# A change to a kernel

A Trainium2 kernel in Tile for eight cores. Each change is traced through the code before it is run; then its result is given, and at the end why.

## The inputs

From the reference program:

~~~python
kernel_name = 'mk_decoder_preln_d1_seqx_r4_b06325'
~~~

The reference program's inputs, by name, type and shape, before any split over the cores:

~~~text
x: bfloat16 [2, 512, 1024]
ctx_4096: bfloat16 [2, 1024, 1024]
L0_attn_Wq: bfloat16 [1024, 1024]
L0_attn_Wk: bfloat16 [1024, 1024]
L0_attn_Wv: bfloat16 [1024, 1024]
L0_attn_Wo: bfloat16 [1024, 1024]
L0_xattn_x1_scale: bfloat16 [1]
L0_xattn_x1_zp: bfloat16 [1]
L0_xattn_x2_scale: bfloat16 [1]
L0_xattn_x2_zp: bfloat16 [1]
L0_ffn_gate_w: bfloat16 [2752, 1024]
L0_ffn_up_w: bfloat16 [2752, 1024]
L0_ffn_down_w: bfloat16 [1024, 2752]
L0_ffn_gate_a: bfloat16 [16, 1024]
L0_ffn_gate_b: bfloat16 [2752, 16]
L0_ffn_up_a: bfloat16 [16, 1024]
L0_ffn_up_b: bfloat16 [2752, 16]
L0_ffn_down_a: bfloat16 [16, 2752]
L0_ffn_down_b: bfloat16 [1024, 16]
~~~

## The kernel

This version passes the check below.

~~~python
import math
import numpy as np
import concourse.bass as bass
import concourse.tile as tile
from concourse import mybir
F32 = mybir.dt.float32
BF = mybir.dt.bfloat16
U8 = mybir.dt.uint8
ALU = mybir.AluOpType
ACTF = mybir.ActivationFunctionType
AX = mybir.AxisListType
GROUPS = [list(range(8))]
EPS = 1e-5
SCALE = 1.0 / math.sqrt(32.0)
HT = [(128 * t, 128) for t in range(9)] + [(1152, 96), (1248, 128)]
def input_shard_spec():
    hg = ("core_b", "hbm")
    return {
        "x": ("core_a", None, None),
        "ctx_4096": ("core_a", None, None),
        "L0_attn_Wq": (hg, None),
        "L0_attn_Wk": (hg, None),
        "L0_attn_Wv": (hg, None),
        "L0_ffn_gate_w": ("hbm", None),
        "L0_ffn_up_w": ("hbm", None),
        "L0_ffn_down_w": (None, "hbm"),
        "L0_ffn_gate_b": ("hbm", None),
        "L0_ffn_up_b": ("hbm", None),
        "L0_ffn_down_a": (None, "hbm"),
    }
def _tables():
    inv = 1.0 / 10000.0 ** (np.arange(0, 32, 2, dtype=np.float64) / 32)
    fr = np.arange(512, dtype=np.float64)[:, None] * inv[None, :]
    emb = np.concatenate([fr, fr], axis=-1)
    cos = np.tile(np.cos(emb).T, (4, 1)).astype(np.float32)
    sin = np.tile(np.sin(emb).T, (4, 1)).astype(np.float32)
    rotT = np.zeros((128, 128), np.float32)
    for h in range(4):
        for j in range(16):
            rotT[32 * h + 16 + j, 32 * h + j] = -1.0
            rotT[32 * h + j, 32 * h + 16 + j] = 1.0
    return (
        np.concatenate([cos, sin], axis=1),
        np.concatenate([rotT, np.eye(128, dtype=np.float32)], axis=1).astype(mybir.dt.np(BF)),
    )
def kernel(tc, ins, outs):
    nc = tc.nc
    out = outs[0]
    x, ctx = ins["x"], ins["ctx_4096"]
    cs_np, ri_np = _tables()
    cs_tab = nc.inline_tensor(cs_np, name="cs_tab")
    ri_tab = nc.inline_tensor(ri_np, name="ri_tab")
    pid_sp = nc.sync.partition_id()
    pid_v = nc.vector.partition_id()
    with (
        tc.sbuf_pool(name="keep", bufs=1) as keep,
        tc.sbuf_pool(name="small", bufs=1) as small,
    ):
        woT = keep.tile([128, 8, 1024], BF, name="woT")
        cq = keep.tile([128, 8, 1024], BF, name="cq")
        gT = keep.tile([128, 8, 1376], BF, name="gT")
        uT = keep.tile([128, 8, 1376], BF, name="uT")
        dT = keep.tile([128, 11, 1024], BF, name="dT")
        aT = keep.tile([128, 8, 128], BF, name="aT")
        daT = keep.tile([128, 11, 128], BF, name="daT")
        bT = keep.tile([128, 1376], BF, name="bT")
        dbT = keep.tile([128, 1024], BF, name="dbT")
        tabs = keep.tile([128, 1024], F32, name="tabs")
        ri = keep.tile([128, 256], BF, name="ri")
        rotT, ident = ri[:, 0:128], ri[:, 128:256]
        ones = keep.tile([128, 32], BF, name="ones")
        epst = keep.tile([128, 1], F32, name="epst")
        xown = keep.tile([128, 1024], BF, name="xown")
        qsc = keep.tile([128, 4], F32, name="qsc")
        qscb = keep.tile([128, 4], BF, name="qscb")
        att = tc.sbuf_pool(name="att", bufs=1)
        with (
            att as ap,
            tc.psum_pool(name="ps1", bufs=2) as ps,
            tc.psum_pool(name="psacc", bufs=1) as psacc,
        ):
            xr = ap.tile([128, 4, 1024], BF, name="xr")
            xnT = ap.tile([128, 8, 512], BF, name="xnT")
            wT = {n: ap.tile([128, 8, 256], BF, name="w" + n) for n in "qkv"}
            nc.scalar.preload_act_table_set("natural_log_exp_and_others")
            for t in range(4):
                nc.sync.dma_start(out=xr[:, t, :], in_=x[0, 128 * t : 128 * t + 128, :])
            nc.gpsimd.dma_start(out=ri[:], in_=ri_tab[:, :])
            nc.gpsimd.dma_start(out=tabs[:], in_=cs_tab[:, :])
            for n, lo in (("q", 0), ("k", 0), ("v", None), ("q", 128), ("k", 128)):
                w = ins["L0_attn_W" + n]
                if lo is None:
                    nc.sync.dma_start_transpose(out=wT[n][:], in_=w[:, :])
                else:
                    nc.sync.dma_start_transpose(
                        out=wT[n][:, :, lo : lo + 128], in_=w[lo : lo + 128, :]
                    )
            nc.vector.memset(ones[:], 1.0)
            nc.vector.memset(epst[:], EPS)
            gbn = ap.tile([128, 11, 128], BF, name="gbn")
            dbn = ap.tile([128, 8, 128], BF, name="dbn")
            nc.gpsimd.memset(gbn[:].bitcast(F32), 0.0)
            nc.gpsimd.memset(dbn[:].bitcast(F32), 0.0)
            nc.gpsimd.memset(aT[:].bitcast(F32), 0.0)
            nc.gpsimd.memset(daT[:].bitcast(F32), 0.0)
            for i, n in enumerate(("x1_scale", "x1_zp", "x2_scale", "x2_zp")):
                nc.gpsimd.dma_start(
                    out=qscb[:, i : i + 1],
                    in_=ins["L0_xattn_" + n][None, :].broadcast_to([128, 1]),
                )
            cr = ap.tile([128, 8, 1024], BF, name="cr")
            for t in range(4):
                nc.sync.dma_start(
                    out=cr[:, 2 * t : 2 * t + 2, :],
                    in_=ctx[0, 256 * t : 256 * t + 256, :].rearrange("(c p) f -> p c f", p=128),
                )
            nc.sync.dma_start(out=xown[:], in_=x[0, bass.ds((pid_sp % 4) * 128, 128), :])
            nc.sync.dma_start_transpose(out=woT[:], in_=ins["L0_attn_Wo"][:, :])
            gw, uw, dw = (ins[f"L0_ffn_{n}_w"] for n in ("gate", "up", "down"))
            WCH = ((0, 384), (384, 768), (768, 1152), (1152, 1376))
            def load_gu(lo, hi):
                nc.sync.dma_start_transpose(out=gT[:, :, lo:hi], in_=gw[lo:hi, :])
                nc.sync.dma_start_transpose(out=uT[:, :, lo:hi], in_=uw[lo:hi, :])
            load_gu(*WCH[0])
            for off, n in ((0, "gate"), (32, "up")):
                b = ins[f"L0_ffn_{n}_b"]
                nc.gpsimd.dma_start(
                    out=gbn[:, 0:9, off : off + 16],
                    in_=b[0:1152, :].rearrange("(t p) r -> p t r", p=128),
                )
                nc.gpsimd.dma_start(out=gbn[0:96, 9, off : off + 16], in_=b[1152:1248, :])
                nc.gpsimd.dma_start(out=gbn[:, 10, off : off + 16], in_=b[1248:1376, :])
            nc.gpsimd.dma_start(
                out=dbn[:, :, 0:16], in_=ins["L0_ffn_down_b"].rearrange("(t p) r -> p t r", p=128)
            )
            cos, sin = tabs[:, 0:512], tabs[:, 512:1024]
            st = ap.tile([128, 4, 2, 6], F32, name="st")
            mv = ap.tile([128, 4, 2], F32, name="mv")
            rs = ap.tile([128, 4], F32, name="rs")
            nm = ap.tile([128, 4], F32, name="nm")
            for t in range(4):
                for c in range(2):
                    nc.vector.bn_stats(st[:, t, c, :], xr[:, t, 512 * c : 512 * c + 512])
                nc.vector.bn_aggr(mv[:, t, :], st[:, t, :, :])
                nc.scalar.activation(rs[:, t : t + 1], mv[:, t, 1:2], ACTF.Ln, bias=epst[:])
                nc.scalar.activation(rs[:, t : t + 1], rs[:, t : t + 1], ACTF.Exp, scale=-0.5)
                nc.vector.scalar_tensor_tensor(
                    nm[:, t : t + 1], mv[:, t, 0:1], -1.0, rs[:, t : t + 1], op0=ALU.mult, op1=ALU.mult
                )
                xn = ap.tile([128, 1024], BF, name="xn", bufs=2)
                nc.scalar.activation(
                    xn[:], xr[:, t, :], ACTF.Identity, bias=nm[:, t : t + 1], scale=rs[:, t : t + 1]
                )
                tp = ps.tile([128, 8, 128], BF, name="tp", tag="a")
                for k in range(8):
                    nc.tensor.transpose(tp[:, k, :], xn[:, 128 * k : 128 * k + 128], ident)
                nc.vector.tensor_copy(xnT[:, :, 128 * t : 128 * t + 128], tp[:])
            qk = {}
            v = ap.tile([128, 4, 256], BF, name="v")
            def proj(n, g):
                p = ps.tile([128, 512], F32, name="pqk", tag="a")
                def mm(k0, k1):
                    for k in range(k0, k1):
                        nc.tensor.matmul(
                            p[:], lhsT=wT[n][:, k, 128 * g : 128 * g + 128], rhs=xnT[:, k, :],
                            start=(k == 0), stop=(k == 7),
                        )
                def fin():
                    raw = ap.tile([128, 512], BF, name="raw", bufs=2)
                    nc.scalar.copy(raw[:], p[:])
                    r = ps.tile([128, 512], F32, name="prot", tag="a")
                    nc.tensor.matmul(r[:], lhsT=rotT, rhs=raw[:], start=True, stop=True)
                    t1 = ap.tile([128, 512], BF, name="t1", bufs=2)
                    t2 = ap.tile([128, 512], BF, name="t2", bufs=2)
                    nc.vector.tensor_tensor(t1[:], p[:], cos, op=ALU.mult)
                    nc.vector.tensor_tensor(t2[:], r[:], sin, op=ALU.mult)
                    o = ap.tile([128, 512], BF, name=f"o{n}{g}")
                    nc.vector.tensor_tensor(o[:], t1[:], t2[:], op=ALU.add)
                    qk[n, g] = o
                return [lambda: mm(0, 4), lambda: (mm(4, 8), fin())]
            def vproj(t):
                p = ps.tile([128, 256], F32, name="pv", tag="a")
                for k in range(8):
                    nc.tensor.matmul(
                        p[:], lhsT=xnT[:, k, 128 * t : 128 * t + 128], rhs=wT["v"][:, k, :],
                        start=(k == 0), stop=(k == 7),
                    )
                nc.vector.tensor_copy(v[:, t, :], p[:])
            send = keep.tile([128, 8, 2, 128], BF, name="send")
            es, acc = {}, {}
            def score(g, kc, half):
                if half == 0:
                    es[g, kc] = ap.tile([128, 4, 512], BF, name="es", bufs=3)
                s = ps.tile([128, 2, 512], F32, name="s", tag="s")
                for j in range(2):
                    h = 2 * half + j
                    nc.tensor.matmul(
                        s[:, j, :],
                        lhsT=qk["k", g][32 * h : 32 * h + 32, 128 * kc : 128 * kc + 128],
                        rhs=qk["q", g][32 * h : 32 * h + 32, :],
                        start=True, stop=True,
                    )
                nc.scalar.activation(
                    es[g, kc][:, 2 * half : 2 * half + 2, :], s[:], ACTF.Exp, scale=SCALE
                )
            def weigh(g, kc):
                if kc == 0:
                    acc[g] = (
                        psacc.tile([128, 512], F32, name="av"),
                        psacc.tile([128, 512], F32, name="den"),
                    )
                av, den = acc[g]
                for h in range(4):
                    nc.tensor.matmul(
                        av[32 * h : 32 * h + 32, :],
                        lhsT=v[:, kc, 128 * g + 32 * h : 128 * g + 32 * h + 32],
                        rhs=es[g, kc][:, h, :], start=(kc == 0), stop=(kc == 3),
                    )
                for h in range(4):
                    nc.tensor.matmul(
                        den[32 * h : 32 * h + 32, :], lhsT=ones[:, 0:32],
                        rhs=es[g, kc][:, h, :], start=(kc == 0), stop=(kc == 3),
                    )
                if kc == 3:
                    rden = ap.tile([128, 512], F32, name="rden", bufs=2)
                    nc.scalar.activation(rden[:], den[:], ACTF.Ln)
                    nc.scalar.activation(rden[:], rden[:], ACTF.Exp, scale=-1.0)
                    for b in range(2):
                        nc.vector.tensor_tensor(
                            send[:, 4 * b : 4 * b + 4, g, :],
                            av[:].rearrange("p (s t) -> p s t", s=4),
                            rden[:].rearrange("p (s t) -> p s t", s=4), op=ALU.mult,
                        )
            for f in proj("q", 0) + proj("k", 0):
                f()
            steps = [(g, kc, half) for g in range(2) for kc in range(4) for half in range(2)]
            fill = {1: [lambda t=t: vproj(t) for t in range(4)]}
            pq = {}
            def lazy(n, i):
                if n not in pq:
                    pq[n] = proj(n, 1)
                pq[n][i]()
            fill[3] = [lambda: lazy("q", 0)]
            fill[4] = [lambda: lazy("q", 1)]
            fill[5] = [lambda: lazy("k", 0)]
            fill[6] = [lambda: lazy("k", 1)]
            for i, st_ in enumerate(steps):
                score(*st_)
                for f in fill.get(i, ()):
                    f()
                if i >= 3 and i % 2 == 1:
                    weigh(*steps[i - 2][:2])
            weigh(1, 3)
            for t0 in range(0, 11, 8):
                p = ps.tile([128, 8, 128], BF, name="pb", tag="a")
                for t in range(t0, min(11, t0 + 8)):
                    lo, n = HT[t]
                    nc.tensor.transpose(p[:, t - t0, 0:n], gbn[0:n, t, :], ident[0:n, 0:n])
                if t0 == 0:
                    nc.vector.tensor_copy(bT[:, 0:1024], p[:].rearrange("p t f -> p (t f)"))
                else:
                    nc.vector.tensor_copy(bT[:, 1024:1152], p[:, 0, :])
                    nc.vector.tensor_copy(bT[:, 1152:1248], p[:, 1, 0:96])
                    nc.vector.tensor_copy(bT[:, 1248:1376], p[:, 2, :])
            p = ps.tile([128, 8, 128], BF, name="pdb", tag="a")
            for t in range(8):
                nc.tensor.transpose(p[:, t, :], dbn[:, t, :], ident)
            nc.vector.tensor_copy(dbT[:], p[:].rearrange("p t f -> p (t f)"))
            nc.vector.tensor_copy(qsc[:], qscb[:])
            inv = keep.tile([128, 2], F32, name="inv")
            nc.vector.reciprocal(inv[:, 0:1], qsc[:, 0:1])
            nc.vector.reciprocal(inv[:, 1:2], qsc[:, 2:3])
            nz = keep.tile([128, 2], F32, name="nz")
            nc.vector.tensor_scalar(nz[:, 0:1], qsc[:, 1:2], -1.0, None, op0=ALU.mult)
            nc.vector.tensor_scalar(nz[:, 1:2], qsc[:, 3:4], -1.0, None, op0=ALU.mult)
            ss = keep.tile([128, 1], F32, name="ss")
            nc.vector.tensor_tensor(ss[:], qsc[:, 0:1], qsc[:, 2:3], op=ALU.mult)
            for t in range(8):
                u = ap.tile([128, 1024], U8, name="cu", bufs=2)
                nc.gpsimd.tensor_scalar(u[:], cr[:, t, :], inv[:, 1:2], qsc[:, 3:4], op0=ALU.mult, op1=ALU.add)
                nc.gpsimd.tensor_scalar(cq[:, t, :], u[:], 1.0, nz[:, 1:2], op0=ALU.mult, op1=ALU.add)
        with (
            tc.sbuf_pool(name="mid", bufs=1) as mp,
            tc.psum_pool(name="ps2", bufs=2) as ps,
        ):
            recv = keep.tile([128, 8, 256], BF, name="recv")
            with tc.collective(replica_groups=GROUPS, shared_outs=[recv[:]], sems=1) as cc:
                (sem,) = cc.sems
                n = cc.remote_dma_broadcast_einops(
                    recv[:], send[:].rearrange("p s g t -> p s (g t)"), remote_sem=sem,
                    rearrange="R p S f -> S p R f",
                )
                cc.wait_inc(sem, n, acquire=[recv[:]])
            at = mp.tile([128, 1024], BF, name="at")
            nc.vector.tensor_copy(
                at[:], recv[:].rearrange("p r f -> p (r f)")[:, bass.ds((pid_v // 4) * 1024, 1024)]
            )
            nc.sync.dma_start_transpose(out=aT[:, :, 0:16], in_=ins["L0_ffn_gate_a"][:, :])
            nc.sync.dma_start_transpose(out=aT[:, :, 32:48], in_=ins["L0_ffn_up_a"][:, :])
            for ch in WCH[1:]:
                load_gu(*ch)
            x1 = mp.tile([128, 1024], F32, name="x1")
            x2 = mp.tile([128, 1024], F32, name="x2")
            st2 = mp.tile([128, 2, 2, 6], F32, name="st2")
            mv2 = mp.tile([128, 2, 2], F32, name="mv2")
            rs2 = mp.tile([128, 2], F32, name="rs2")
            def norm(i, src):
                for c in range(2):
                    nc.vector.bn_stats(st2[:, i, c, :], src[:, 512 * c : 512 * c + 512])
                nc.vector.bn_aggr(mv2[:, i, :], st2[:, i, :, :])
                nc.scalar.activation(rs2[:, i : i + 1], mv2[:, i, 1:2], ACTF.Ln, bias=epst[:])
                nc.scalar.activation(rs2[:, i : i + 1], rs2[:, i : i + 1], ACTF.Exp, scale=-0.5)
            for c in range(2):
                p = ps.tile([128, 512], F32, name="pm", tag="a")
                for k in range(8):
                    nc.tensor.matmul(
                        p[:], lhsT=at[:, 128 * k : 128 * k + 128], rhs=woT[:, k, 512 * c : 512 * c + 512],
                        start=(k == 0), stop=(k == 7),
                    )
                nc.vector.tensor_tensor(
                    x1[:, 512 * c : 512 * c + 512], p[:], xown[:, 512 * c : 512 * c + 512], op=ALU.add
                )
            norm(0, x1)
            q1 = mp.tile([128, 1024], BF, name="q1")
            rsi = mp.tile([128, 1], F32, name="rsi")
            nc.vector.tensor_tensor(rsi[:], rs2[:, 0:1], inv[:, 0:1], op=ALU.mult)
            bi = mp.tile([128, 1], F32, name="bi")
            nc.vector.scalar_tensor_tensor(
                bi[:], mv2[:, 0, 0:1], rsi[:], qsc[:, 1:2], op0=ALU.mult, op1=ALU.subtract
            )
            nc.vector.tensor_scalar(bi[:], bi[:], -1.0, None, op0=ALU.mult)
            f = mp.tile([128, 1024], U8, name="f")
            nc.vector.tensor_scalar(f[:], x1[:], rsi[:], bi[:], op0=ALU.mult, op1=ALU.add)
            nc.vector.tensor_scalar(q1[:], f[:], 1.0, nz[:, 0:1], op0=ALU.mult, op1=ALU.add)
            def transposed(src, dst):
                p = ps.tile([128, 8, 128], BF, name="ptr", tag="a")
                for k in range(8):
                    nc.tensor.transpose(p[:, k, :], src[:, 128 * k : 128 * k + 128], ident)
                nc.vector.tensor_copy(dst, p[:])
            q1T = mp.tile([128, 8, 128], BF, name="q1T")
            transposed(q1, q1T[:])
            for c in range(2):
                p = ps.tile([128, 512], F32, name="pm", tag="a")
                for k in range(8):
                    nc.tensor.matmul(
                        p[:], lhsT=q1T[:, k, :], rhs=cq[:, k, 512 * c : 512 * c + 512],
                        start=(k == 0), stop=(k == 7),
                    )
                nc.vector.scalar_tensor_tensor(
                    x2[:, 512 * c : 512 * c + 512], p[:], ss[:], x1[:, 512 * c : 512 * c + 512],
                    op0=ALU.mult, op1=ALU.add,
                )
            norm(1, x2)
            h = mp.tile([128, 1024], BF, name="h")
            nc.vector.tensor_scalar(
                h[:], x2[:], mv2[:, 1, 0:1], rs2[:, 1:2], op0=ALU.subtract, op1=ALU.mult
            )
            hT = mp.tile([128, 8, 128], BF, name="hT")
            nc.scalar.preload_act_table(ACTF.Silu)
            transposed(h, hT[:])
            hall = mp.tile([128, 8, 1024], BF, name="hall")
            with tc.collective(replica_groups=GROUPS, shared_outs=[hall[:]], sems=1) as cc:
                (sem,) = cc.sems
                n = cc.remote_dma_broadcast_einops(
                    hall[:], hT[:].rearrange("p k t -> p (k t)"), remote_sem=sem, repeat="R p f -> S p R f",
                )
                cc.wait_inc(sem, n, acquire=[hall[:]])
            mate = (pid_v // 2) * 2 + (1 - (pid_v % 2))
            hT2 = mp.tile([128, 8, 128], BF, name="hT2")
            nc.vector.tensor_copy(
                hT2[:].rearrange("p k t -> p (k t)"),
                hall[:].rearrange("p r f -> p (r f)")[:, bass.ds(mate * 1024, 1024)],
            )
            nc.sync.dma_start_transpose(out=daT[:, 0:10, 0:16], in_=ins["L0_ffn_down_a"][:, 0:1280])
            nc.sync.dma_start_transpose(out=daT[:, 10:11, 0:16], in_=ins["L0_ffn_down_a"][:, 1248:1376])
            nc.sync.dma_start_transpose(out=dT[:, 0:10, :], in_=dw[:, 0:1280])
            nc.sync.dma_start_transpose(out=dT[:, 10:11, :], in_=dw[:, 1248:1376])
            def gate_up(hx, name):
                hid = mp.tile([128, 11, 128], BF, name="hid" + name)
                tp = ps.tile([128, 128], F32, name="tlp", tag="a")
                for k in range(8):
                    nc.tensor.matmul(tp[:], lhsT=aT[:, k, :], rhs=hx[:, k, :], start=(k == 0), stop=(k == 7))
                tl = mp.tile([128, 2, 128], BF, name="tl" + name)
                nc.vector.memset(tl[:], 0.0)
                nc.vector.tensor_copy(tl[0:16, 0, :], tp[0:16, :])
                nc.vector.tensor_copy(tl[32:48, 1, :], tp[32:48, :])
                for t0 in range(0, 11, 4):
                    tiles = HT[t0 : t0 + 4]
                    gp = ps.tile([128, 4, 128], F32, name="gp", tag="g")
                    up = ps.tile([128, 4, 128], F32, name="up", tag="u")
                    for i, (lo, m) in enumerate(tiles):
                        for w, p, r0 in ((gT, gp, 0), (uT, up, 1)):
                            for k in range(8):
                                nc.tensor.matmul(
                                    p[0:m, i, :], lhsT=w[:, k, lo : lo + m], rhs=hx[:, k, :],
                                    start=(k == 0), stop=False,
                                )
                            nc.tensor.matmul(
                                p[0:m, i, :], lhsT=bT[:, lo : lo + m], rhs=tl[:, r0, :],
                                start=False, stop=True,
                            )
                    sg = mp.tile([128, 4, 128], F32, name="sg", bufs=2)
                    full = [(0, len(tiles), 128)] if t0 < 8 else [(0, 1, 128), (1, 2, 96), (2, 3, 128)]
                    for a, b, m in full:
                        nc.scalar.activation(sg[0:m, a:b, :], gp[0:m, a:b, :], ACTF.Silu)
                        nc.vector.tensor_tensor(
                            hid[0:m, t0 + a : t0 + b, :], up[0:m, a:b, :], sg[0:m, a:b, :], op=ALU.mult
                        )
                return hid
            hid_o = gate_up(hT, "o")
            hid_m = gate_up(hT2, "m")
            def down(hid, name, width, done):
                tp = ps.tile([128, 128], F32, name="dlp", tag="a")
                for t, (lo, m) in enumerate(HT):
                    nc.tensor.matmul(tp[:], lhsT=daT[0:m, t, :], rhs=hid[0:m, t, :], start=(t == 0), stop=(t == 10))
                dl = mp.tile([128, 128], BF, name="dl" + name)
                nc.vector.tensor_copy(dl[:], tp[:])
                for c in range(1024 // width):
                    sl = slice(width * c, width * c + width)
                    p = ps.tile([128, width], F32, name="pd", tag="d")
                    for t, (lo, m) in enumerate(HT):
                        nc.tensor.matmul(
                            p[:], lhsT=hid[0:m, t, :], rhs=dT[0:m, t, sl], start=(t == 0), stop=False,
                        )
                    nc.tensor.matmul(p[:], lhsT=dl[:], rhs=dbT[:, sl], start=False, stop=True)
                    done(c, sl, p)
            pall = [mp.tile([128, 8, 512], BF, name=f"pall{c}") for c in range(2)]
            yall = [mp.tile([128, 8, 256], BF, name=f"yall{c}") for c in range(4)]
            with tc.collective(
                replica_groups=GROUPS, shared_outs=[t[:] for t in pall + yall], sems=6
            ) as cc:
                def mate_done(c, sl, p):
                    part = mp.tile([128, 512], BF, name=f"part{c}")
                    nc.scalar.copy(part[:], p[:])
                    n = cc.remote_dma_broadcast_einops(
                        pall[c][:], part[:], remote_sem=cc.sems[c], repeat="R p f -> S p R f",
                    )
                    cc.wait_inc(cc.sems[c], n, acquire=[pall[c][:]])
                    nc.vector.tensor_tensor(
                        x2[:, sl], x2[:, sl],
                        pall[c][:].rearrange("p r f -> p (r f)")[:, bass.ds(mate * 512, 512)],
                        op=ALU.add,
                    )
                down(hid_m, "m", 512, mate_done)
                def own_done(c, sl, p):
                    y = mp.tile([128, 256], BF, name=f"y{c}")
                    nc.vector.tensor_tensor(y[:], p[:], x2[:, sl], op=ALU.add)
                    n = cc.remote_dma_broadcast_einops(
                        yall[c][:], y[:], remote_sem=cc.sems[2 + c], repeat="R p f -> S p R f",
                    )
                    cc.wait_inc(cc.sems[2 + c], n, acquire=[yall[c][:]])
                    nc.sync.dma_start(
                        out=out.rearrange("b (s p) f -> p (b s) f", p=128)[:, :, sl], in_=yall[c][:]
                    )
                down(hid_o, "o", 256, own_done)
~~~

## The check

Each version is built for the chip and then run in the instruction-level simulator with its race detector on. The run must end, and the outputs must be finite and agree with the reference within bounds. A version can fail by a data race, a semaphore race, a deadlock, NaN or inf, wrong values, a read of memory that it has not written, or a refusal by the build. The simulator fills memory that was never written with NaN and refuses most reads of bytes that still belong to an earlier tile. Tile gives a tile its slot at its first write; tiles of one tag take their slots in the order in which the code first writes them, while other ready work may be reordered; a deadlock over slots is found when the kernel is built.

## Change 1, to the kernel above

~~~diff
--- before.py
+++ after.py
@@ -50,11 +50,11 @@
     cs_np, ri_np = _tables()
     cs_tab = nc.inline_tensor(cs_np, name="cs_tab")
     ri_tab = nc.inline_tensor(ri_np, name="ri_tab")
-    pid_sp = nc.sync.partition_id()
+    ENG = mybir.EngineType
     pid_v = nc.vector.partition_id()
     with (
         tc.sbuf_pool(name="keep", bufs=1) as keep,
-        tc.sbuf_pool(name="small", bufs=1) as small,
+        tc.manual_schedule(engines={ENG.PE, ENG.Activation, ENG.SP}),
     ):
         woT = keep.tile([128, 8, 1024], BF, name="woT")
         cq = keep.tile([128, 8, 1024], BF, name="cq")
@@ -86,8 +86,10 @@
             for t in range(4):
                 nc.sync.dma_start(out=xr[:, t, :], in_=x[0, 128 * t : 128 * t + 128, :])
             nc.gpsimd.dma_start(out=ri[:], in_=ri_tab[:, :])
-            nc.gpsimd.dma_start(out=tabs[:], in_=cs_tab[:, :])
-            for n, lo in (("q", 0), ("k", 0), ("v", None), ("q", 128), ("k", 128)):
+            for n, lo in (("q", 0), ("k", 0), ("t", 0), ("v", None), ("q", 128), ("k", 128)):
+                if n == "t":
+                    nc.sync.dma_start(out=tabs[:], in_=cs_tab[:, :])
+                    continue
                 w = ins["L0_attn_W" + n]
                 if lo is None:
                     nc.sync.dma_start_transpose(out=wT[n][:], in_=w[:, :])
@@ -97,8 +99,8 @@
                     )
             nc.vector.memset(ones[:], 1.0)
             nc.vector.memset(epst[:], EPS)
-            gbn = ap.tile([128, 11, 128], BF, name="gbn")
-            dbn = ap.tile([128, 8, 128], BF, name="dbn")
+            gbn = keep.tile([128, 11, 128], BF, name="gbn")
+            dbn = keep.tile([128, 8, 128], BF, name="dbn")
             nc.gpsimd.memset(gbn[:].bitcast(F32), 0.0)
             nc.gpsimd.memset(dbn[:].bitcast(F32), 0.0)
             nc.gpsimd.memset(aT[:].bitcast(F32), 0.0)
@@ -108,12 +110,12 @@
                     out=qscb[:, i : i + 1],
                     in_=ins["L0_xattn_" + n][None, :].broadcast_to([128, 1]),
                 )
-            cr = ap.tile([128, 8, 1024], BF, name="cr")
             for t in range(4):
                 nc.sync.dma_start(
-                    out=cr[:, 2 * t : 2 * t + 2, :],
+                    out=cq[:, 2 * t : 2 * t + 2, :],
                     in_=ctx[0, 256 * t : 256 * t + 256, :].rearrange("(c p) f -> p c f", p=128),
                 )
+            pid_sp = nc.sync.partition_id()
             nc.sync.dma_start(out=xown[:], in_=x[0, bass.ds((pid_sp % 4) * 128, 128), :])
             nc.sync.dma_start_transpose(out=woT[:], in_=ins["L0_attn_Wo"][:, :])
             gw, uw, dw = (ins[f"L0_ffn_{n}_w"] for n in ("gate", "up", "down"))
@@ -137,26 +139,43 @@
             st = ap.tile([128, 4, 2, 6], F32, name="st")
             mv = ap.tile([128, 4, 2], F32, name="mv")
             rs = ap.tile([128, 4], F32, name="rs")
-            nm = ap.tile([128, 4], F32, name="nm")
-            for t in range(4):
+            qk = {}
+            v = ap.tile([128, 4, 256], BF, name="v")
+            def ln1(t):
                 for c in range(2):
                     nc.vector.bn_stats(st[:, t, c, :], xr[:, t, 512 * c : 512 * c + 512])
                 nc.vector.bn_aggr(mv[:, t, :], st[:, t, :, :])
                 nc.scalar.activation(rs[:, t : t + 1], mv[:, t, 1:2], ACTF.Ln, bias=epst[:])
                 nc.scalar.activation(rs[:, t : t + 1], rs[:, t : t + 1], ACTF.Exp, scale=-0.5)
-                nc.vector.scalar_tensor_tensor(
-                    nm[:, t : t + 1], mv[:, t, 0:1], -1.0, rs[:, t : t + 1], op0=ALU.mult, op1=ALU.mult
-                )
                 xn = ap.tile([128, 1024], BF, name="xn", bufs=2)
-                nc.scalar.activation(
-                    xn[:], xr[:, t, :], ACTF.Identity, bias=nm[:, t : t + 1], scale=rs[:, t : t + 1]
-                )
+                nc.vector.tensor_scalar(
+                    xn[:], xr[:, t, :], mv[:, t, 0:1], rs[:, t : t + 1], op0=ALU.subtract, op1=ALU.mult
+                )
+                return xn
+            def flip(t, xn):
                 tp = ps.tile([128, 8, 128], BF, name="tp", tag="a")
                 for k in range(8):
                     nc.tensor.transpose(tp[:, k, :], xn[:, 128 * k : 128 * k + 128], ident)
-                nc.vector.tensor_copy(xnT[:, :, 128 * t : 128 * t + 128], tp[:])
-            qk = {}
-            v = ap.tile([128, 4, 256], BF, name="v")
+                nc.scalar.copy(xnT[:, :, 128 * t : 128 * t + 128], tp[:])
+            qk0 = ps.tile([128, 2, 512], F32, name="qk0", tag="s")
+            def proj0(t):
+                for i, n in enumerate("qk"):
+                    for k in range(8):
+                        nc.tensor.matmul(
+                            qk0[:, i, 128 * t : 128 * t + 128], lhsT=wT[n][:, k, 0:128],
+                            rhs=xnT[:, k, 128 * t : 128 * t + 128], start=(k == 0), stop=(k == 7),
+                        )
+            def fin(n, g, p, r):
+                raw = ap.tile([128, 512], BF, name="raw", bufs=2)
+                nc.scalar.copy(raw[:], p)
+                nc.tensor.matmul(r, lhsT=rotT, rhs=raw[:], start=True, stop=True)
+                t1 = ap.tile([128, 512], BF, name="t1", bufs=2)
+                t2 = ap.tile([128, 512], BF, name="t2", bufs=2)
+                nc.vector.tensor_tensor(t1[:], p, cos, op=ALU.mult)
+                nc.vector.tensor_tensor(t2[:], r, sin, op=ALU.mult)
+                o = ap.tile([128, 512], BF, name=f"o{n}{g}")
+                nc.vector.tensor_tensor(o[:], t1[:], t2[:], op=ALU.add)
+                qk[n, g] = o
             def proj(n, g):
                 p = ps.tile([128, 512], F32, name="pqk", tag="a")
                 def mm(k0, k1):
@@ -165,19 +184,11 @@
                             p[:], lhsT=wT[n][:, k, 128 * g : 128 * g + 128], rhs=xnT[:, k, :],
                             start=(k == 0), stop=(k == 7),
                         )
-                def fin():
-                    raw = ap.tile([128, 512], BF, name="raw", bufs=2)
-                    nc.scalar.copy(raw[:], p[:])
+                def last():
+                    mm(4, 8)
                     r = ps.tile([128, 512], F32, name="prot", tag="a")
-                    nc.tensor.matmul(r[:], lhsT=rotT, rhs=raw[:], start=True, stop=True)
-                    t1 = ap.tile([128, 512], BF, name="t1", bufs=2)
-                    t2 = ap.tile([128, 512], BF, name="t2", bufs=2)
-                    nc.vector.tensor_tensor(t1[:], p[:], cos, op=ALU.mult)
-                    nc.vector.tensor_tensor(t2[:], r[:], sin, op=ALU.mult)
-                    o = ap.tile([128, 512], BF, name=f"o{n}{g}")
-                    nc.vector.tensor_tensor(o[:], t1[:], t2[:], op=ALU.add)
-                    qk[n, g] = o
-                return [lambda: mm(0, 4), lambda: (mm(4, 8), fin())]
+                    fin(n, g, p[:], r[:])
+                return [lambda: mm(0, 4), last]
             def vproj(t):
                 p = ps.tile([128, 256], F32, name="pv", tag="a")
                 for k in range(8):
@@ -186,6 +197,16 @@
                         start=(k == 0), stop=(k == 7),
                     )
                 nc.vector.tensor_copy(v[:, t, :], p[:])
+            flip(0, ln1(0))
+            for t in range(1, 4):
+                flip(t, ln1(t))
+                proj0(t - 1)
+            proj0(3)
+            rot0 = ps.tile([128, 2, 512], F32, name="rot0", tag="s")
+            fin("q", 0, qk0[:, 0, :], rot0[:, 0, :])
+            fin("k", 0, qk0[:, 1, :], rot0[:, 1, :])
+            vproj(0)
+            vproj(1)
             send = keep.tile([128, 8, 2, 128], BF, name="send")
             es, acc = {}, {}
             def score(g, kc, half):
@@ -231,10 +252,8 @@
                             av[:].rearrange("p (s t) -> p s t", s=4),
                             rden[:].rearrange("p (s t) -> p s t", s=4), op=ALU.mult,
                         )
-            for f in proj("q", 0) + proj("k", 0):
-                f()
             steps = [(g, kc, half) for g in range(2) for kc in range(4) for half in range(2)]
-            fill = {1: [lambda t=t: vproj(t) for t in range(4)]}
+            fill = {0: [lambda: vproj(2)], 1: [lambda: vproj(3)]}
             pq = {}
             def lazy(n, i):
                 if n not in pq:
@@ -251,21 +270,6 @@
                 if i >= 3 and i % 2 == 1:
                     weigh(*steps[i - 2][:2])
             weigh(1, 3)
-            for t0 in range(0, 11, 8):
-                p = ps.tile([128, 8, 128], BF, name="pb", tag="a")
-                for t in range(t0, min(11, t0 + 8)):
-                    lo, n = HT[t]
-                    nc.tensor.transpose(p[:, t - t0, 0:n], gbn[0:n, t, :], ident[0:n, 0:n])
-                if t0 == 0:
-                    nc.vector.tensor_copy(bT[:, 0:1024], p[:].rearrange("p t f -> p (t f)"))
-                else:
-                    nc.vector.tensor_copy(bT[:, 1024:1152], p[:, 0, :])
-                    nc.vector.tensor_copy(bT[:, 1152:1248], p[:, 1, 0:96])
-                    nc.vector.tensor_copy(bT[:, 1248:1376], p[:, 2, :])
-            p = ps.tile([128, 8, 128], BF, name="pdb", tag="a")
-            for t in range(8):
-                nc.tensor.transpose(p[:, t, :], dbn[:, t, :], ident)
-            nc.vector.tensor_copy(dbT[:], p[:].rearrange("p t f -> p (t f)"))
             nc.vector.tensor_copy(qsc[:], qscb[:])
             inv = keep.tile([128, 2], F32, name="inv")
             nc.vector.reciprocal(inv[:, 0:1], qsc[:, 0:1])
@@ -277,7 +281,7 @@
             nc.vector.tensor_tensor(ss[:], qsc[:, 0:1], qsc[:, 2:3], op=ALU.mult)
             for t in range(8):
                 u = ap.tile([128, 1024], U8, name="cu", bufs=2)
-                nc.gpsimd.tensor_scalar(u[:], cr[:, t, :], inv[:, 1:2], qsc[:, 3:4], op0=ALU.mult, op1=ALU.add)
+                nc.gpsimd.tensor_scalar(u[:], cq[:, t, :], inv[:, 1:2], qsc[:, 3:4], op0=ALU.mult, op1=ALU.add)
                 nc.gpsimd.tensor_scalar(cq[:, t, :], u[:], 1.0, nz[:, 1:2], op0=ALU.mult, op1=ALU.add)
         with (
             tc.sbuf_pool(name="mid", bufs=1) as mp,
@@ -291,6 +295,24 @@
                     rearrange="R p S f -> S p R f",
                 )
                 cc.wait_inc(sem, n, acquire=[recv[:]])
+            for t0 in range(0, 11, 8):
+                p = ps.tile([128, 8, 128], BF, name="pb", tag="g")
+                for t in range(t0, min(11, t0 + 8)):
+                    lo, n = HT[t]
+                    nc.tensor.transpose(p[:, t - t0, 0:n], gbn[0:n, t, :], ident[0:n, 0:n])
+                if t0 == 0:
+                    nc.vector.tensor_copy(bT[:, 0:1024], p[:].rearrange("p t f -> p (t f)"))
+                else:
+                    nc.vector.tensor_copy(bT[:, 1024:1152], p[:, 0, :])
+                    nc.vector.tensor_copy(bT[:, 1152:1248], p[:, 1, 0:96])
+                    nc.vector.tensor_copy(bT[:, 1248:1376], p[:, 2, :])
+            p = ps.tile([128, 8, 128], BF, name="pdb", tag="g")
+            for t in range(8):
+                nc.tensor.transpose(p[:, t, :], dbn[:, t, :], ident)
+            nc.vector.tensor_copy(dbT[:], p[:].rearrange("p t f -> p (t f)"))
+            warm = ps.tile([128, 512], F32, name="warm", tag="u")
+            for i in range(16):
+                nc.tensor.matmul(warm[:], lhsT=woT[:, 0, 0:128], rhs=woT[:, i % 8, 0:512], start=True, stop=True)
             at = mp.tile([128, 1024], BF, name="at")
             nc.vector.tensor_copy(
                 at[:], recv[:].rearrange("p r f -> p (r f)")[:, bass.ds((pid_v // 4) * 1024, 1024)]
@@ -356,7 +378,7 @@
                 h[:], x2[:], mv2[:, 1, 0:1], rs2[:, 1:2], op0=ALU.subtract, op1=ALU.mult
             )
             hT = mp.tile([128, 8, 128], BF, name="hT")
-            nc.scalar.preload_act_table(ACTF.Silu)
+            tc.keep_in_program_order(nc.scalar.preload_act_table(ACTF.Silu))
             transposed(h, hT[:])
             hall = mp.tile([128, 8, 1024], BF, name="hall")
             with tc.collective(replica_groups=GROUPS, shared_outs=[hall[:]], sems=1) as cc:
@@ -409,12 +431,14 @@
                 return hid
             hid_o = gate_up(hT, "o")
             hid_m = gate_up(hT2, "m")
-            def down(hid, name, width, done):
+            def down_lora(hid, name):
                 tp = ps.tile([128, 128], F32, name="dlp", tag="a")
                 for t, (lo, m) in enumerate(HT):
                     nc.tensor.matmul(tp[:], lhsT=daT[0:m, t, :], rhs=hid[0:m, t, :], start=(t == 0), stop=(t == 10))
                 dl = mp.tile([128, 128], BF, name="dl" + name)
                 nc.vector.tensor_copy(dl[:], tp[:])
+                return dl
+            def down(hid, dl, width, done):
                 for c in range(1024 // width):
                     sl = slice(width * c, width * c + width)
                     p = ps.tile([128, width], F32, name="pd", tag="d")
@@ -424,6 +448,8 @@
                         )
                     nc.tensor.matmul(p[:], lhsT=dl[:], rhs=dbT[:, sl], start=False, stop=True)
                     done(c, sl, p)
+            dl_o = down_lora(hid_o, "o")
+            dl_m = down_lora(hid_m, "m")
             pall = [mp.tile([128, 8, 512], BF, name=f"pall{c}") for c in range(2)]
             yall = [mp.tile([128, 8, 256], BF, name=f"yall{c}") for c in range(4)]
             with tc.collective(
@@ -441,7 +467,7 @@
                         pall[c][:].rearrange("p r f -> p (r f)")[:, bass.ds(mate * 512, 512)],
                         op=ALU.add,
                     )
-                down(hid_m, "m", 512, mate_done)
+                down(hid_m, dl_m, 512, mate_done)
                 def own_done(c, sl, p):
                     y = mp.tile([128, 256], BF, name=f"y{c}")
                     nc.vector.tensor_tensor(y[:], p[:], x2[:, sl], op=ALU.add)
@@ -452,4 +478,4 @@
                     nc.sync.dma_start(
                         out=out.rearrange("b (s p) f -> p (b s) f", p=128)[:, :, sl], in_=yall[c][:]
                     )
-                down(hid_o, "o", 256, own_done)
+                down(hid_o, dl_o, 256, own_done)
~~~

### Trace

1. The diff, in order.
   - `pid_sp` moves to just before the `xown` load. The empty `small` pool gives way to `tc.manual_schedule` over PE, Activation and SP.
   - The `tabs` load moves from the gpsimd queue to sync, third in the weight loop.
   - `gbn` (2816 B) and `dbn` (2048 B) move from pool `att` to `keep`.
   - `cr` (16384 B) goes; ctx lands in `cq`.
   - LN1 applies on VectorE, `nm` goes, and the `xnT` copy moves to ScalarE.
   - `qk0` and `rot0` (two banks each, tag "s") replace group 0's `proj`. `fin` takes APs, and `vproj(0..1)` runs early.
   - The bias transposes move into `ps2` under tag "g". `warm` (tag "u") adds 16 matmuls.
   - The Silu preload is wrapped, and `down_lora` is split out for both hids.

2. PSUM in the first phase. Tag "a" has 2 slots of 1 bank, since `tp` is 8·128·2 = 2048 B. Tag "s" has 2 slots of 2 banks, and `psacc` holds `av` and `den`: 2 + 4 + 2 = 8. In `ps2`, tags a, g, u and d have two one-bank slots each, again 8; `pb` and `pdb` are 2048 B and `warm` is 2048 B. All fit.

3. Does the repeated `start=(k == 0)` in `proj0` harm earlier columns? At t=0, q writes columns 0:128 of bank 0 with k=0..7, then k writes bank 1. At t=1 the start clears the bits of the whole of bank 0, but columns 0:128 were finished at `stop=(k == 7)`. The Trainium skill's PSUM page says that only bits are cleared and data stays. At t=3 columns 384:512 follow in the same way. No two groups are open in one bank, so the sums survive until `fin`.

4. Does program order on PE and ACT close a cycle over slots?
   - ACT runs Ln0, Exp0, copy0, Ln1, Exp1, copy1. Copy0 waits for transposes 0, which wait for `xn` from VectorE, which waits only for Exp0.
   - PE runs flip 0, flip 1, proj0(0), flip 2, proj0(1), flip 3, proj0(2), proj0(3). Flip 2 needs the "a" slot that copy0 released.
   - The first `s` takes `qk0`'s slot after both `t1` reads, and the second takes `rot0`'s after both `t2` reads. Both tiles are read in `fin`, which is issued before `score`.
   - Trips: i=0 runs vproj(2), i=1 vproj(3), i=3 `pqk` for q, and i=4 `prot` beside it: two "a" slots. i=5 and i=6 repeat for k.
   - `es` has 3 slots. The fourth first write is at i=6, after kc=0 was weighed at i=3.
   - At i=9 the `den` Ln waits for PE work already issued; PE's first g=1 write at i=11 waits for `send`, behind that Ln and Exp. Every wait points to earlier work.

5. Operands. `tensor_scalar` on `xn` has two F32 [128,1] scalars in SBUF and gives (x − mean)·rstd, as before. `nc.scalar.copy` reads BF from PSUM, where any dtype may be read, and writes SBUF. In `fin` each `tensor_tensor` has one PSUM input beside `cos` or `sin`. These are legal.

6. Who writes `cq` before `nc.gpsimd.tensor_scalar(u[:], cq[:, t, :], ...)`? The four ctx DMAs write `cq[:, 2t:2t+2, :]` for t=0..3, thus all eight rows. The second op then overwrites row t after `u` has been read from it. Tile tracks the read-then-write on the same tile, and the matmuls read `cq` only later. The moved `tabs` load is issued before any `cos` read and is tracked likewise.

7. Second phase. `gbn` and `dbn` stay alive because they are now in `keep`. The three transposed tiles rotate tag "g" before any `gp`, and each is drained by `tensor_copy`. `warm` reads `woT`, loaded earlier, and has no reader. `dl_o` and `dl_m` are produced before `down` uses them. In the text `aT` comes after the first exchange and `daT` after `hall`. The inner workings of `tc.manual_schedule` and `keep_in_program_order` are not printed.

8. SBUF space, since `keep` grew while `mid` did not shrink. Does `keep` plus `mid` still fit? Small tiles are counted at 32 B.
   - `keep`, big: `woT` 16384 + `cq` 16384 + `gT` 22016 + `uT` 22016 + `dT` 22528 = 99328.
   - `aT` 2048, `daT` 2816, `bT` 2752, `dbT` 2048: 108992. `tabs` 4096, `ri` 512, `ones` 64, `xown` 2048: 115712.
   - `epst`, `qsc`, `qscb`, `inv`, `nz`, `ss`: 6·32 = 192, giving 115904. `send` 4096 and `recv` 4096: 124096.
   - New: `gbn` 2816 + `dbn` 2048 = 4864, so `keep` = 128960.

9. `mid`, by name.
   - `at` 2048, `x1` 4096, `x2` 4096, `st2` 96, and `mv2`, `rs2`, `rsi`, `bi` 128: 10464.
   - `q1` 2048, `f` 1024, `q1T` 2048, `h` 2048, `hT` 2048, `hT2` 2048: 21728. `hall` 16384: 38112.
   - `hid` 2·2816, `tl` 2·512, `sg` 2·2048, `dl` 2·256, `part` 2·1024: 13312, giving 51424.
   - `pall` 2·8192, `yall` 4·4096, `y` 4·512: 34816, giving 86240.
   - Sum 128960 + 86240 = 215200 B per partition.

10. Against the limit: the skill's SBUF page gives 224 KiB active less 16 KiB of DMA-descriptor scratch, about 208 KiB = 212992 B. The total is over by 2208 B. Before the change it was 215200 − 4864 = 210336 B, which fits with 2656 B to spare, so the count agrees with a passing kernel. Removing `cr` relieves only `att`, which is closed before `mid` opens and does not help here. Could `mid` share dead bytes? Every tile there has its own name and hence its own slots, and the `keep` pool stays open throughout.

11. Weighing. Order, bits, dependencies and operands close. The one finding is the move `gbn = keep.tile(...)` and `dbn = keep.tile(...)`: 4864 B added beside a phase with 2656 B free. If pool slots are reserved for the life of the pool, the build runs out of SBUF on every schedule. The doubt is the exact usable size and whether the allocator reuses bytes of finished tiles. The forecast is a refusal for space.

Verdict before the run: the build refuses it (chance of passing: 42 in 100).

### Result

The version was refused by the build.

~~~text
ValueError: Not enough space for pool "mid" with 84.21875 kb per partition, max_allocated=0 in MemoryType.SB. There was 81.90625 kb per partition left
Pool allocated at kernel.py:326
~~~

## Trying a fix

Steps 8 to 10 found this. Pool `mid` needs 84.21875 KiB, exactly their 86240 B; 81.90625 KiB, 83872 B, is left, so 2368 B are missing: their 2208 plus 160 uncounted. `tabs`, dead after attention, holds 4096 B in `keep`; moving it to `att` leaves the bias move intact.

~~~diff
--- before.py
+++ after.py
@@ -66,5 +66,4 @@
         bT = keep.tile([128, 1376], BF, name="bT")
         dbT = keep.tile([128, 1024], BF, name="dbT")
-        tabs = keep.tile([128, 1024], F32, name="tabs")
         ri = keep.tile([128, 256], BF, name="ri")
         rotT, ident = ri[:, 0:128], ri[:, 128:256]
@@ -81,4 +80,5 @@
         ):
             xr = ap.tile([128, 4, 1024], BF, name="xr")
+            tabs = ap.tile([128, 1024], F32, name="tabs")
             xnT = ap.tile([128, 8, 512], BF, name="xnT")
             wT = {n: ap.tile([128, 8, 256], BF, name="w" + n) for n in "qkv"}
~~~

`mid` gets 83872 + 4096 = 87968 B for its 86240, so 1728 B stay free. `cos` and `sin` are read only in `fin`, inside `att`. That pool holds about 64 KB and has lost the 16384 B of `cr`, so 4096 B more fit. The remaining risk is a second fault in the fixed orders of PE, Activation and SP that the refusal hid; the walk over slots in step 4 speaks against one. Chance of passing: 82 in 100.

The patched version passed the check.

The run confirms that 4096 B out of `keep` lets `mid` fit, and it shows no second fault behind the refusal; the patched version was not run on a chip. The patch cures the shortage for the check and gives up no part of the change: `gbn` and `dbn` stay in `keep`. With 1728 B spare by count, `ones` (64 B), read only in `weigh`, could move to `att` too.

## Why change 1 failed

A pool must fit whole in what the open pools leave; the refusal itself says so by setting the need of `mid` against the space left. Tiles in `keep` count until the kernel ends, whether or not they are still read. Before the change, `gbn = ap.tile(...)` and `dbn = ap.tile(...)` lay in `att`, which closes before `mid` opens, and `mid` had 2496 B to spare. Their 4864 B in `keep` used that up, and dropping `cr` relieved only `att`.

On a chip. The build refuses this version, so no program exists and nothing reaches a chip.

The trace in hindsight. Steps 8 to 10 decided it, by adding both pools in bytes. Step 10 is false in "over by 2208 B" and "2656 B to spare": by the message it is 2368 B over and, 4864 B earlier, 2496 B spare. Step 11 repeats the second number in "2656 B free". The gap of 160 B arises because step 10 took the page's "about 208 KiB" as 212992 B, while step 8's `keep` plus the space left is 212832 B; what holds the difference is not printed. Step 5 is false in "each `tensor_tensor` has one PSUM input": the third in `fin` adds `t1` and `t2`, both in SBUF, which is legal too and has no part in the refusal. Step 10 is also loose in "Every tile there has its own name": the `sg` tiles of both `gate_up` calls share one name and its two slots, as step 9 counts them, so the sum stands. The refusal settles both doubts of step 11: bytes of finished tiles in `keep` are not lent to `mid`, and the usable size lies close under 208 KiB. The patched version passed with `tabs` in `att` and the rest of the change in place, which agrees with what step 4 found on slots.

To carry over. When tiles move from a pool that closes early into one that stays open, add up the open pools of each later phase in bytes and compare with the space left, even where other tiles of the early pool were removed.
